# A change to a kernel

A Trainium2 kernel in Tile for eight cores. Each change is traced through the code before it is run; then its result is given, and at the end why.

## The inputs

From the reference program:

~~~python
kernel_name = 'mk_conv_preact_d1_conv_nchw256_r4_735293'
_drawn_inputs = setup_float32
def setup_float32(seed: int=0):
    np.random.seed(seed)
    _w = jnp.asarray
    def _rec_inputs():
        import jax
        import jax.numpy as jnp
        _gk = jax.random.key(0)
        x = -0.0002091 + 1 * jax.random.normal(jax.random.fold_in(_gk, 1), (32, 64, 56, 56), jnp.float32)
        return x
    x = _rec_inputs()
    def _L0_conv_setup():
        import jax, jax.numpy as jnp
        import numpy as np
        B, CIN, COUT, H, W, K, KH, KW = (32, 64, 64, 56, 56, 4, 3, 3)
        STRIDE, PAD = ((1, 1), [(1, 1), (1, 1)])
        key = jax.random.key(0)
        ks = jax.random.split(key, 8)
        s_w = 1.0 / np.sqrt(CIN * KH * KW)
        return {'x': jax.random.normal(ks[0], (B, CIN, H, W), jnp.float32), 'weight': jax.random.normal(ks[1], (K, COUT, CIN, KH, KW), jnp.float32) * s_w, 'bias': jax.random.normal(ks[2], (K, COUT), jnp.float32) * s_w, 'fc1_w': jax.random.normal(ks[3], (K, CIN), jnp.float32) / np.sqrt(CIN), 'fc1_b': jax.random.normal(ks[4], (K,), jnp.float32) * 0.01, 'fc2_w': jax.random.normal(ks[5], (K, K), jnp.float32) / np.sqrt(K), 'fc2_b': jax.random.normal(ks[6], (K,), jnp.float32) * 0.01}
    _L0_conv_all = _L0_conv_setup()
    _L0_conv_in = {k: v for k, v in _L0_conv_all.items() if k in ('weight', 'bias', 'fc1_w', 'fc1_b', 'fc2_w', 'fc2_b')}
    del _L0_conv_all
    return {'x': x, 'L0_conv_weight': _L0_conv_in['weight'], 'L0_conv_bias': _L0_conv_in['bias'], 'L0_conv_fc1_w': _L0_conv_in['fc1_w'], 'L0_conv_fc1_b': _L0_conv_in['fc1_b'], 'L0_conv_fc2_w': _L0_conv_in['fc2_w'], 'L0_conv_fc2_b': _L0_conv_in['fc2_b']}
def setup_float32(seed=0):
    import zlib
    import numpy as np
    out = dict(_drawn_inputs(seed))
    spreads = {}
    factors = {'L0_conv_bias': 3.014,
     'L0_conv_fc1_w': 8.0,
     'L0_conv_fc1_b': 8.0,
     'L0_conv_fc2_w': 8.0,
     'L0_conv_fc2_b': 8.0}
    for name, (base, spread) in spreads.items():
        noise = np.random.default_rng([zlib.crc32(name.encode()), seed]).standard_normal(out[name].shape)
        drawn = base * np.exp(spread * noise) if base else spread * noise
        out[name] = jnp.asarray(drawn.astype(out[name].dtype))
    for name, factor in factors.items():
        out[name] = (out[name] * factor).astype(out[name].dtype)
    return out
def setup_inputs():
    return {k: jnp.asarray(v).astype(jnp.bfloat16) for k, v in setup_float32(0).items()}
~~~

## The kernel

This version passes the check below.

~~~python
import numpy as np
from concourse import bass, mybir
from concourse.libnrt import ArmIdentity
from concourse.kernels.custom_comms.operand import get_peer_info
F32 = mybir.dt.float32
BF16 = mybir.dt.bfloat16
ALU = mybir.AluOpType
ACTF = mybir.ActivationFunctionType
AX = mybir.AxisListType
ET = mybir.EngineType
EPS = 1e-5
UNITS = 4
W = 56
ROWS = [[5, 7, 8, 8], [7, 7, 7, 7], [7, 7, 7, 7], [7, 7, 7, 7]]
CHUNKS = [(u, sum(rs[:i]), r) for u, rs in enumerate(ROWS) for i, r in enumerate(rs)]
TAPS = [(dy, dx) for dx in (0, -1, 1) for dy in (0, -1, 1)]
def input_shard_spec():
    return {"x": (("core_a", "core_b", "hbm"), None, None, None)}
def _consts():
    c = np.arange(128) % 64
    n = 28 * W
    g = (c[:, None] // 2 == c[None, :] // 2).astype(np.float32) / (4 * n)
    same = (c[:, None] == c[None, :]).astype(np.float32) / (2 * n)
    eye = np.eye(128, 4, dtype=np.float32)
    return np.ascontiguousarray(np.concatenate([g, same - g, eye], axis=1))
def _eye():
    c = np.arange(128) % 64
    return (c[:, None] == np.arange(64)[None, :]).astype(np.float32)
def flat(a):
    return a.rearrange("p a b -> p (a b)")
def kernel(tc, ins, outs):
    nc = tc.nc
    x, out = ins["x"], outs[0]
    w, cb = ins["L0_conv_weight"], ins["L0_conv_bias"]
    f1w, f1b = ins["L0_conv_fc1_w"], ins["L0_conv_fc1_b"]
    f2w, f2b = ins["L0_conv_fc2_w"], ins["L0_conv_fc2_b"]
    o = out.rearrange("(r u) c (h y) w -> u r h c (y w)", r=8, h=2)
    xv = x.rearrange("u c y w -> u c (y w)")
    gtab = nc.inline_tensor(_consts())
    etab = nc.inline_tensor(_eye())
    cores = {a.logical: a.pa for a in (ArmIdentity(k, n=128) for k in range(128))}
    with (
        tc.sbuf_pool(name="sb", bufs=1) as sb,
        tc.psum_pool(name="pc", bufs=3) as pc,
        tc.psum_pool(name="pa", bufs=3) as pa,
        tc.psum_pool(name="ps", bufs=1) as ps,
    ):
        xr = [sb.tile([128, 30, W], BF16, name=f"xr{u}") for u in range(UNITS)]
        xn = [sb.tile([128, 30, W], BF16, name=f"xn{u}") for u in range(UNITS)]
        kt = sb.tile([128, 260], F32, name="kt")
        eye = sb.tile([128, 64], F32, name="eye")
        wt = sb.tile([128, 2, 576], BF16, name="wt")
        row = sb.tile([1, 4, 4], BF16, name="row")
        row2 = sb.tile([1, 4], BF16, name="row2")
        rowb = sb.tile([1, 4], BF16, name="rowb")
        f1 = sb.tile([4, 64], BF16, name="f1")
        bt = sb.tile([4, 64], BF16, name="bt")
        land = [sb.tile([128, 8, r * W], BF16, name=f"land{k}") for k, (u, q, r) in enumerate(CHUNKS)]
        warm = sb.tile([128, 256], BF16, name="warm")
        gm, dm = kt[:, 0:128], kt[:, 128:256]
        class Batch:
            def __init__(s, us):
                s.us, s.n = us, len(us)
                t = lambda name, shape, dt=F32: sb.tile(shape, dt, name=f"{name}_{us[0]}")
                n = s.n
                s.P = 2
                s.st = t("st", [128, 2, n, 2] if n > 1 else [128, 2, 2])
                s.me = t("me", [128, 2, n])
                s.nv = t("nv", [128, n])
                s.d = t("d", [128, n])
                s.lnv = t("lnv", [128, n])
                s.rstd = t("rstd", [128, n])
                s.pooled = t("pooled", [64, n])
                s.lt = t("lt", [128, n, 4, 5])
                s.lg = t("lg", [128, n, 4])
                s.nmx = t("nmx", [128, n])
                s.e = t("e", [128, n, 4])
                s.s = t("s", [128, n])
                s.r = t("r", [128, n])
                s.at = t("at", [128, n, 4])
                s.ab = t("ab", [128, n, 4])
                s.am = t("am", [128, 2, n, 64], BF16)
                s.aggb = t("aggb", [128, n])
                s.wd = t("wd", [128, 9, n, 128], BF16)
                s.junk = t("junk", [128, 28, W], BF16)
                s.junk2 = t("junk2", [128, 28, W], BF16)
            def slot(s, q, i, part):
                return s.st[:, part, q : q + 1] if s.n == 1 else s.st[:, q, i, part : part + 1]
        b0, b1 = Batch([0]), Batch([1, 2, 3])
        units = {u: (b, i) for b in (b0, b1) for i, u in enumerate(b.us)}
        with tc.manual_schedule(engines={ET.PE, ET.DVE, ET.Activation, ET.SP, ET.Pool}):
            def half(u, r0, r1, engs):
                for h, eng in enumerate(engs):
                    lo, hi = (r0, r1 + (r1 == 28)) if h == 0 else (r0 - (r0 == 0), r1)
                    eng.dma_start(
                        out=flat(xr[u][64 * h : 64 * h + 64, 1 + lo : 1 + hi, :]),
                        in_=xv[u, :, (28 * h + lo) * W : (28 * h + hi) * W],
                    )
            nc.vector.memset(warm[:], 0.0)
            half(0, 0, 28, (nc.sync, nc.sync))
            nc.scalar.preload_act_table_set("natural_log_exp_and_others")
            nc.sync.dma_start(out=kt[:], in_=gtab[:])
            nc.sync.dma_start(out=row[0:1, :, :], in_=f2w.rearrange("(a j) k -> a j k", a=1))
            nc.sync.dma_start(out=f1[:], in_=f1w[:, :])
            nc.sync.dma_start(out=rowb[0:1, :], in_=f1b.rearrange("(a j) -> a j", a=1))
            nc.sync.dma_start(out=row2[0:1, :], in_=f2b.rearrange("(a j) -> a j", a=1))
            nc.sync.dma_start(out=wt[:], in_=w.rearrange("(j k) o i a b -> (k o) j (i a b)", j=2))
            nc.sync.dma_start(out=eye[:], in_=etab[:])
            nc.sync.dma_start(out=bt[:], in_=cb[:, :])
            for u in range(1, UNITS):
                half(u, 0, 28, (nc.sync, nc.sync))
            pid = nc.sync.partition_id()
            ones = sb.tile([1, 128], BF16, name="ones")
            nc.gpsimd.memset(b0.st[:], 0.0)
            for u in range(UNITS):
                nc.gpsimd.memset(xr[u][0:64, 0:1, :], 0.0)
                nc.gpsimd.memset(xr[u][64:128, 29:30, :], 0.0)
            nc.gpsimd.memset(ones[:], 1.0)
            e4 = sb.tile([4, 6], BF16, name="e4")
            for c in range(3):
                nc.gpsimd.tensor_copy(
                    e4[:, 2 * c : 2 * c + 2], kt[0:4, 256:260].rearrange("p (b a) -> p a b", b=2)[:, c % 2, :]
                )
            nc.gpsimd.memset(b1.st[:], 0.0)
            for b in (b0, b1):
                nc.gpsimd.memset(b.wd[0:64, :, :, 64:128], 0.0)
                nc.gpsimd.memset(b.wd[64:128, :, :, 0:64], 0.0)
            dummy = pa.tile([128, 512], F32, name="ag")
            def heat(count, cols):
                for _ in range(count):
                    nc.tensor.matmul(
                        dummy[:, 0:cols], warm[:, 0:128], warm[:, 0:cols], start=True, stop=True, skip_group_check=True
                    )
            def vsum(b, u, part, r0, r1):
                i = b.us.index(u)
                nc.vector.tensor_scalar(
                    flat(b.junk[:, r0:r1, :]), flat(xr[u][:, 1 + r0 : 1 + r1, :]), 1.0, 0.0, ALU.mult, ALU.add,
                    accum_out=b.slot(0, i, part),
                )
            def vsq(b, u, part, r0, r1):
                i = b.us.index(u)
                a = flat(xr[u][:, 1 + r0 : 1 + r1, :])
                nc.vector.scalar_tensor_tensor(
                    flat(b.junk[:, r0:r1, :]), a, 1.0, a, ALU.mult, ALU.mult, accum_out=b.slot(1, i, part)
                )
            def asq(b, u, part, r0, r1):
                i = b.us.index(u)
                nc.scalar.activation(
                    flat(b.junk2[:, r0:r1, :]), flat(xr[u][:, 1 + r0 : 1 + r1, :]), ACTF.Square,
                    accum_out=b.slot(1, i, part),
                )
            def moments_first(b):
                mm = lambda d, l, r, first, last: nc.tensor.matmul(d, l, r, start=first, stop=last, skip_group_check=True)
                pst = ps.tile([128, 64], F32, name="pst")
                pd = pa.tile([128, 512], F32, name="ag")
                b.pd = pd[:, 0:1]
                mm(pst[:, 0:2], gm, b.st[:, 0], True, False)
                heat(1, 128)
                mm(pst[:, 0:2], gm, b.st[:, 1], False, True)
                mm(pd[:, 0:1], dm, b.st[:, 1, 0:1], True, True)
                nc.vector.tensor_scalar(b.nv[:], pst[:, 0:1], pst[:, 0:1], pst[:, 1:2], ALU.mult, ALU.subtract)
                nc.vector.tensor_scalar(b.nv[:], b.nv[:], 0.0, EPS, ALU.min, ALU.subtract)
                nc.scalar.activation(b.lnv[:], b.nv[:], ACTF.Ln, scale=-1.0)
                nc.scalar.activation(b.rstd[:], b.lnv[:], ACTF.Exp, scale=-0.5)
                nc.vector.tensor_copy(b.me[:, 0], pst[:, 0:1])
            def moments(b):
                n, P = b.n, b.P
                pst = ps.tile([128, 64], F32, name="pst")
                pd = pa.tile([128, 512], F32, name="ag")
                nc.tensor.matmul(
                    pst[:, 0 : 2 * n * P], gm, b.st[:].rearrange("p a b c -> p (a b c)"), start=True, stop=True, skip_group_check=True
                )
                nc.tensor.matmul(
                    pd[:, 0 : n * P], dm, b.st[:, 0].rearrange("p b c -> p (b c)"), start=True, stop=True, skip_group_check=True
                )
                nc.vector.tensor_reduce(
                    b.me[:].rearrange("p a b -> p (a b)"),
                    pst[:, 0 : 2 * n * P].rearrange("p (a c) -> p a c", c=P), AX.X, ALU.add,
                )
                nc.vector.tensor_tensor(b.nv[:], b.me[:, 0], b.me[:, 0], ALU.mult)
                nc.vector.tensor_tensor(b.nv[:], b.nv[:], b.me[:, 1], ALU.subtract)
                nc.vector.tensor_scalar(b.nv[:], b.nv[:], 0.0, EPS, ALU.min, ALU.subtract)
                nc.scalar.activation(b.lnv[:], b.nv[:], ACTF.Ln, scale=-1.0)
                nc.scalar.activation(b.rstd[:], b.lnv[:], ACTF.Exp, scale=-0.5)
                nc.vector.tensor_reduce(
                    b.d[:], pd[:, 0 : n * P].rearrange("p (a c) -> p a c", c=P), AX.X, ALU.add
                )
                b.pd = b.d
            def norm(u, r0, r1):
                b, i = units[u]
                nc.vector.tensor_scalar(
                    flat(xn[u][:, r0:r1, :]), flat(xr[u][:, r0:r1, :]),
                    b.me[:, 0, i : i + 1], b.rstd[:, i : i + 1], ALU.subtract, ALU.mult,
                )
                if r0 == 0:
                    nc.vector.memset(xn[u][0:64, 0:1, :], 0.0)
                if r1 == 30:
                    nc.vector.memset(xn[u][64:128, 29:30, :], 0.0)
            def hidden(b):
                nc.vector.tensor_tensor(b.pooled[:], b.pd[0:64], b.rstd[0:64], ALU.mult)
                b.z = ps.tile([128, 64], F32, name="sp")
                for i in range(b.n):
                    zz = b.z[:, 4 * i : 4 * i + 4]
                    nc.tensor.matmul(zz, ones[:], rowb[:], start=True, stop=False, skip_group_check=True)
                    nc.tensor.matmul(
                        zz, b.pooled[:, i : i + 1].broadcast_to([64, 128]), f1T[:], start=False, stop=True, skip_group_check=True
                    )
            def logits(b):
                for i in range(b.n):
                    nc.vector.scalar_tensor_tensor(
                        b.lt[:, i, :, 0:4], b.z[:, 4 * i : 4 * i + 4].unsqueeze(1).broadcast_to([128, 4, 4]), 0.0,
                        rep[:, 0:16].rearrange("p (a b) -> p a b", b=4), ALU.max, ALU.mult,
                    )
                nc.vector.tensor_reduce(b.lg[:], b.lt[:], AX.X, ALU.add)
                nc.vector.tensor_reduce(b.nmx[:], b.lg[:], AX.X, ALU.max, negate=True)
                for i in range(b.n):
                    nc.scalar.activation(b.e[:, i], b.lg[:, i], ACTF.Exp, bias=b.nmx[:, i : i + 1])
            def fold(b):
                n = b.n
                if n == 1:
                    nc.vector.tensor_tensor(
                        b.am[:, :, 0], eye[:].unsqueeze(1).broadcast_to([128, 2, 64]),
                        b.e[:, 0, 0:2].unsqueeze(2).broadcast_to([128, 2, 64]), ALU.mult,
                    )
                nc.vector.tensor_reduce(b.s[:], b.e[:], AX.X, ALU.add)
                nc.vector.reciprocal(b.r[:], b.s[:])
                if n > 1:
                    nc.vector.tensor_tensor(b.at[:], b.e[:], b.r[:].unsqueeze(2).broadcast_to([128, n, 4]), ALU.mult)
                    for j in range(2):
                        nc.vector.tensor_tensor(
                            b.am[:, j], eye[:].unsqueeze(1).broadcast_to([128, n, 64]),
                            b.at[:, :, j : j + 1].broadcast_to([128, n, 64]), ALU.mult,
                        )
            def bias(b):
                n = b.n
                if n == 1:
                    nc.vector.scalar_tensor_tensor(b.ab[:, 0], b.e[:, 0], b.r[:], rep[:, 20:24], ALU.mult, ALU.mult, accum_out=b.aggb[:])
                else:
                    nc.vector.tensor_tensor(b.ab[:], b.at[:], rep[:, 20:24].unsqueeze(1).broadcast_to([128, n, 4]), ALU.mult)
                    nc.vector.tensor_reduce(b.aggb[:], b.ab[:], AX.X, ALU.add)
            def aggregate(b):
                n = b.n
                step = 3 if n == 1 else 2
                for t0 in range(0, 9, step):
                    m = min(step, 9 - t0)
                    ag = pa.tile([128, 512], F32, name="ag")
                    for i in range(m):
                        dy, dx = TAPS[t0 + i]
                        tap = (dy + 1) * 3 + dx + 1
                        for j in range(2):
                            lw = wt[:, j, :].rearrange("p (i t) -> p t i", t=9)[:, tap, :]
                            for h in range(2):
                                nc.tensor.matmul(
                                    ag[64 * h : 64 * h + 64, 64 * n * i : 64 * n * (i + 1)], lw,
                                    b.am[:, j].rearrange("p a b -> p (a b)"), start=(j == 0), stop=(j == 1), skip_group_check=True,
                                )
                    v = lambda h: ag[64 * h : 64 * h + 64, 0 : 64 * n * m].rearrange("p (t f) -> p t f", f=64)
                    d = lambda h: b.wd[64 * h : 64 * h + 64, t0 : t0 + m, :, 64 * h : 64 * h + 64].rearrange("p t n f -> p (t n) f")
                    for h in range(2):
                        if t0 // step % 2 == 0:
                            if n == 1:
                                nc.vector.tensor_scalar(d(h), v(h), b.r[64 * h : 64 * h + 64], None, ALU.mult)
                            else:
                                nc.vector.tensor_copy(d(h), v(h))
                        else:
                            nc.scalar.activation(d(h), v(h), ACTF.Copy, scale=b.r[64 * h : 64 * h + 64] if n == 1 else 1.0)
            accs = {}
            def conv(k):
                u, q, rows = CHUNKS[k]
                b, i = units[u]
                acc = pc.tile([128, 8, W], F32, name="acc")
                accs[k] = acc
                for n, (dy, dx) in enumerate(TAPS):
                    r0 = q + 1 + dy
                    ow = slice(max(0, -dx), W - max(0, dx))
                    iw = slice(max(0, dx), W + min(0, dx))
                    nc.tensor.matmul(
                        acc[:, 0:rows, ow], b.wd[:, n, i, :], xn[u][:, r0 : r0 + rows, iw],
                        start=(n == 0), stop=(n == 8), skip_group_check=True,
                    )
            def evac(k):
                u, q, rows = CHUNKS[k]
                b, i = units[u]
                nc.vector.scalar_tensor_tensor(
                    land[k][:, 0, :], flat(accs.pop(k)[:, 0:rows, :]), b.aggb[:, i : i + 1],
                    flat(xr[u][:, 1 + q : 1 + q + rows, :]), ALU.add, ALU.add,
                )
            heat(18, 256)
            asq(b0, 0, 1, 0, 25)
            vsq(b0, 0, 0, 25, 28)
            vsum(b0, 0, 1, 0, 28)
            moments_first(b0)
            sp = ps.tile([128, 64], F32, name="sp")
            mm = lambda d, l, r: nc.tensor.matmul(d, l, r, start=True, stop=True, skip_group_check=True)
            for h in range(2):
                for c in range(2):
                    p, a = slice(64 * h, 64 * h + 64), (c + h) % 2
                    mm(sp[p, 8 * c : 8 * c + 8], ones[:, 0:64], row[:].rearrange("p (b a) k -> p a b k", b=2)[:, a])
                    mm(sp[p, 16 + 2 * c : 18 + 2 * c], ones[:, 0:64], row2[:].rearrange("p (b a) -> p a b", b=2)[:, a])
            mm(sp[0:64, 24:28], f1[:], e4[:, 0:4].rearrange("p (a b) -> p b a", b=2))
            rep = sb.tile([128, 24], F32, name="rep")
            nc.vector.tensor_copy(rep[:, 0:20], sp[:, 0:20])
            f1T = sb.tile([64, 4], F32, name="f1T")
            nc.vector.tensor_copy(f1T[:], sp[0:64, 24:28])
            for b in (b0, b1):
                for i in range(b.n):
                    nc.gpsimd.tensor_copy(b.lt[:, i, :, 4:5], rep[:, 16:20].unsqueeze(2))
            heat(2, 128)
            hidden(b0)
            norm(0, 0, 9)
            heat(10, 128)
            logits(b0)
            norm(0, 9, 17)
            fold(b0)
            aggregate(b0)
            norm(0, 17, 30)
            sp2 = ps.tile([128, 64], F32, name="sp")
            mm(sp2[0:64, 0:4], bt[:], e4[:, 0:4])
            mm(sp2[64:128, 0:4], bt[:], e4[:, 2:6])
            conv(0)
            conv(1)
            nc.vector.tensor_copy(rep[:, 20:24], sp2[:, 0:4])
            bias(b0)
            asq(b1, 1, 0, 0, 28)
            vsum(b1, 1, 0, 0, 28)
            asq(b1, 2, 0, 0, 28)
            asq(b1, 3, 0, 0, 14)
            evac(0)
            vsum(b1, 2, 0, 0, 28)
            vsum(b1, 3, 0, 0, 28)
            evac(1)
            vsq(b1, 3, 1, 14, 28)
            conv(2)
            moments(b1)
            conv(3)
            hidden(b1)
            norm(1, 0, 30)
            logits(b1)
            evac(2)
            fold(b1)
            evac(3)
            aggregate(b1)
            bias(b1)
            for k in range(4, 16):
                conv(k)
                if k in (5, 8):
                    norm(2 if k == 5 else 3, 0, 30)
                evac(k)
        K = len(CHUNKS)
        with tc.collective(replica_groups=[list(range(8))], shared_outs=[t[:, 1:8, :] for t in land], sems=K) as cc:
            for arm in tc.SwitchCoreId([ET.Pool], n=128):
                rank = arm.logical % 8
                base = arm.logical - rank
                if rank == 0:
                    cc.wait_entry_barrier(synchronizes=[t[:, 1:8, :] for t in land])
                    arrivals = sum(
                        get_peer_info(cores[base + s], arm.pa).peer_dma_mask.bit_count() for s in range(1, 8)
                    )
                    for k in range(K):
                        cc.wait_inc(cc.sems[k], arrivals, acquire=[land[k][:, 1:8, :]])
                else:
                    to = get_peer_info(arm.pa, cores[base])
                    for k in range(K):
                        cc.remote_dma(
                            land[k][:, rank, :],
                            land[k][:, 0, :],
                            remote_sem=cc.sems[k],
                            pid=to.peer_pid,
                            routing_id=to.peer_routing_id,
                            dma_engine_mask=to.peer_dma_mask,
                        )
        with tc.If(pid == 0):
            for k, (u, q, rows) in enumerate(CHUNKS):
                f = slice(q * W, (q + rows) * W)
                for lo in (0, 1) if k == 0 else (0,):
                    for h in range(2):
                        hi = 1 if k == 0 and lo == 0 else 8
                        nc.sync.dma_start(
                            out=o[u, lo:hi, h, :, f].rearrange("r c f -> c r f"), in_=land[k][64 * h : 64 * h + 64, lo:hi, :]
                        )
~~~

## The check

Each version is built for the chip and then run in the instruction-level simulator with its race detector on. The run must end, and the outputs must be finite and agree with the reference within bounds. A version can fail by a data race, a semaphore race, a deadlock, NaN or inf, wrong values, a read of memory that it has not written, or a refusal by the build. The simulator fills memory that was never written with NaN and refuses most reads of bytes that still belong to an earlier tile. Tile gives a tile its slot at its first write; tiles of one tag take their slots in the order in which the code first writes them, while other ready work may be reordered; a deadlock over slots is found when the kernel is built.

## Change 1, to the kernel above

~~~diff
--- before.py
+++ after.py
@@ -11,7 +11,7 @@
 EPS = 1e-5
 UNITS = 4
 W = 56
-ROWS = [[5, 7, 8, 8], [7, 7, 7, 7], [7, 7, 7, 7], [7, 7, 7, 7]]
+ROWS = [[5, 9], [7, 7], [7, 7], [7, 7]]
 CHUNKS = [(u, sum(rs[:i]), r) for u, rs in enumerate(ROWS) for i, r in enumerate(rs)]
 TAPS = [(dy, dx) for dx in (0, -1, 1) for dy in (0, -1, 1)]
 def input_shard_spec():
@@ -25,7 +25,7 @@
     return np.ascontiguousarray(np.concatenate([g, same - g, eye], axis=1))
 def _eye():
     c = np.arange(128) % 64
-    return (c[:, None] == np.arange(64)[None, :]).astype(np.float32)
+    return (c[:, None] == np.arange(64)[None, :]).astype(mybir.dt.np(BF16))
 def flat(a):
     return a.rearrange("p a b -> p (a b)")
 def kernel(tc, ins, outs):
@@ -34,28 +34,29 @@
     w, cb = ins["L0_conv_weight"], ins["L0_conv_bias"]
     f1w, f1b = ins["L0_conv_fc1_w"], ins["L0_conv_fc1_b"]
     f2w, f2b = ins["L0_conv_fc2_w"], ins["L0_conv_fc2_b"]
-    o = out.rearrange("(r u) c (h y) w -> u r h c (y w)", r=8, h=2)
+    o = out.rearrange("(r u) c (h b y) w -> u r h b c (y w)", r=8, h=2, b=2)
     xv = x.rearrange("u c y w -> u c (y w)")
     gtab = nc.inline_tensor(_consts())
     etab = nc.inline_tensor(_eye())
     cores = {a.logical: a.pa for a in (ArmIdentity(k, n=128) for k in range(128))}
     with (
         tc.sbuf_pool(name="sb", bufs=1) as sb,
-        tc.psum_pool(name="pc", bufs=3) as pc,
+        tc.psum_pool(name="pc", bufs=4) as pc,
         tc.psum_pool(name="pa", bufs=3) as pa,
         tc.psum_pool(name="ps", bufs=1) as ps,
     ):
         xr = [sb.tile([128, 30, W], BF16, name=f"xr{u}") for u in range(UNITS)]
         xn = [sb.tile([128, 30, W], BF16, name=f"xn{u}") for u in range(UNITS)]
         kt = sb.tile([128, 260], F32, name="kt")
-        eye = sb.tile([128, 64], F32, name="eye")
+        eye = sb.tile([128, 64], BF16, name="eye")
         wt = sb.tile([128, 2, 576], BF16, name="wt")
+        wo = sb.tile([128, 2, 9, 64], BF16, name="wo")
         row = sb.tile([1, 4, 4], BF16, name="row")
         row2 = sb.tile([1, 4], BF16, name="row2")
         rowb = sb.tile([1, 4], BF16, name="rowb")
         f1 = sb.tile([4, 64], BF16, name="f1")
         bt = sb.tile([4, 64], BF16, name="bt")
-        land = [sb.tile([128, 8, r * W], BF16, name=f"land{k}") for k, (u, q, r) in enumerate(CHUNKS)]
+        land = [sb.tile([128, 8, 2, r * W], BF16, name=f"land{k}") for k, (u, q, r) in enumerate(CHUNKS)]
         warm = sb.tile([128, 256], BF16, name="warm")
         gm, dm = kt[:, 0:128], kt[:, 128:256]
         class Batch:
@@ -81,13 +82,13 @@
                 s.ab = t("ab", [128, n, 4])
                 s.am = t("am", [128, 2, n, 64], BF16)
                 s.aggb = t("aggb", [128, n])
-                s.wd = t("wd", [128, 9, n, 128], BF16)
+                s.wd = t("wd", [128, 9, n, 64], BF16)
                 s.junk = t("junk", [128, 28, W], BF16)
                 s.junk2 = t("junk2", [128, 28, W], BF16)
             def slot(s, q, i, part):
                 return s.st[:, part, q : q + 1] if s.n == 1 else s.st[:, q, i, part : part + 1]
-        b0, b1 = Batch([0]), Batch([1, 2, 3])
-        units = {u: (b, i) for b in (b0, b1) for i, u in enumerate(b.us)}
+        bs = b0, b1, b2 = Batch([0]), Batch([1]), Batch([2, 3])
+        units = {u: (b, i) for b in bs for i, u in enumerate(b.us)}
         with tc.manual_schedule(engines={ET.PE, ET.DVE, ET.Activation, ET.SP, ET.Pool}):
             def half(u, r0, r1, engs):
                 for h, eng in enumerate(engs):
@@ -121,11 +122,9 @@
                 nc.gpsimd.tensor_copy(
                     e4[:, 2 * c : 2 * c + 2], kt[0:4, 256:260].rearrange("p (b a) -> p a b", b=2)[:, c % 2, :]
                 )
-            nc.gpsimd.memset(b1.st[:], 0.0)
-            for b in (b0, b1):
-                nc.gpsimd.memset(b.wd[0:64, :, :, 64:128], 0.0)
-                nc.gpsimd.memset(b.wd[64:128, :, :, 0:64], 0.0)
-            dummy = pa.tile([128, 512], F32, name="ag")
+            for b in (b1, b2):
+                nc.gpsimd.memset(b.st[:], 0.0)
+            dummy = pc.tile([128, 512], F32, name="acc")
             def heat(count, cols):
                 for _ in range(count):
                     nc.tensor.matmul(
@@ -155,7 +154,6 @@
                 pd = pa.tile([128, 512], F32, name="ag")
                 b.pd = pd[:, 0:1]
                 mm(pst[:, 0:2], gm, b.st[:, 0], True, False)
-                heat(1, 128)
                 mm(pst[:, 0:2], gm, b.st[:, 1], False, True)
                 mm(pd[:, 0:1], dm, b.st[:, 1, 0:1], True, True)
                 nc.vector.tensor_scalar(b.nv[:], pst[:, 0:1], pst[:, 0:1], pst[:, 1:2], ALU.mult, ALU.subtract)
@@ -186,19 +184,23 @@
                     b.d[:], pd[:, 0 : n * P].rearrange("p (a c) -> p a c", c=P), AX.X, ALU.add
                 )
                 b.pd = b.d
-            def norm(u, r0, r1):
+            def norm(u, part):
                 b, i = units[u]
+                if part is None or part == 2:
+                    r = slice(0 if part is None else 28, 30)
+                    v = lambda t: flat(t[u][:, r, :])
+                else:
+                    v = lambda t: t[u][:, 0:28, :].rearrange("p (b r) w -> p b (r w)", b=2)[:, :, 392 * part : 392 * part + 392]
                 nc.vector.tensor_scalar(
-                    flat(xn[u][:, r0:r1, :]), flat(xr[u][:, r0:r1, :]),
-                    b.me[:, 0, i : i + 1], b.rstd[:, i : i + 1], ALU.subtract, ALU.mult,
-                )
-                if r0 == 0:
+                    v(xn), v(xr), b.me[:, 0, i : i + 1], b.rstd[:, i : i + 1], ALU.subtract, ALU.mult,
+                )
+                if part in (None, 0):
                     nc.vector.memset(xn[u][0:64, 0:1, :], 0.0)
-                if r1 == 30:
+                if part in (None, 2):
                     nc.vector.memset(xn[u][64:128, 29:30, :], 0.0)
             def hidden(b):
                 nc.vector.tensor_tensor(b.pooled[:], b.pd[0:64], b.rstd[0:64], ALU.mult)
-                b.z = ps.tile([128, 64], F32, name="sp")
+                b.z = pa.tile([128, 512], F32, name="ag")
                 for i in range(b.n):
                     zz = b.z[:, 4 * i : 4 * i + 4]
                     nc.tensor.matmul(zz, ones[:], rowb[:], start=True, stop=False, skip_group_check=True)
@@ -240,57 +242,60 @@
                     nc.vector.tensor_reduce(b.aggb[:], b.ab[:], AX.X, ALU.add)
             def aggregate(b):
                 n = b.n
-                step = 3 if n == 1 else 2
-                for t0 in range(0, 9, step):
-                    m = min(step, 9 - t0)
+                for g in range(3):
                     ag = pa.tile([128, 512], F32, name="ag")
-                    for i in range(m):
-                        dy, dx = TAPS[t0 + i]
+                    for i in range(3):
+                        dy, dx = TAPS[3 * g + i]
                         tap = (dy + 1) * 3 + dx + 1
                         for j in range(2):
-                            lw = wt[:, j, :].rearrange("p (i t) -> p t i", t=9)[:, tap, :]
                             for h in range(2):
                                 nc.tensor.matmul(
-                                    ag[64 * h : 64 * h + 64, 64 * n * i : 64 * n * (i + 1)], lw,
+                                    ag[64 * h : 64 * h + 64, 64 * n * i : 64 * n * (i + 1)], wo[:, j, tap, :],
                                     b.am[:, j].rearrange("p a b -> p (a b)"), start=(j == 0), stop=(j == 1), skip_group_check=True,
                                 )
-                    v = lambda h: ag[64 * h : 64 * h + 64, 0 : 64 * n * m].rearrange("p (t f) -> p t f", f=64)
-                    d = lambda h: b.wd[64 * h : 64 * h + 64, t0 : t0 + m, :, 64 * h : 64 * h + 64].rearrange("p t n f -> p (t n) f")
-                    for h in range(2):
-                        if t0 // step % 2 == 0:
-                            if n == 1:
-                                nc.vector.tensor_scalar(d(h), v(h), b.r[64 * h : 64 * h + 64], None, ALU.mult)
-                            else:
-                                nc.vector.tensor_copy(d(h), v(h))
-                        else:
-                            nc.scalar.activation(d(h), v(h), ACTF.Copy, scale=b.r[64 * h : 64 * h + 64] if n == 1 else 1.0)
+                    v = ag[:, 0 : 192 * n]
+                    d = b.wd[:, 3 * g : 3 * g + 3].rearrange("p t n f -> p (t n f)")
+                    scale = b.r[:] if n == 1 else 1.0
+                    if g % 2 == 0:
+                        nc.vector.tensor_scalar(d, v, scale, None, ALU.mult)
+                    else:
+                        nc.scalar.activation(d, v, ACTF.Copy, scale=scale)
             accs = {}
+            def residual(k):
+                u, q, rows = CHUNKS[k]
+                accs[k] = [pc.tile([128, 9, W], F32, name="acc") for h in range(2)]
+                for h in range(2):
+                    for b in range(2):
+                        r0 = 14 * b + q + 1
+                        nc.tensor.matmul(
+                            accs[k][h][64 * b : 64 * b + 64, 0:rows, :], eye[64 * h : 64 * h + 64, :],
+                            xr[u][64 * h : 64 * h + 64, r0 : r0 + rows, :], start=True, stop=False, skip_group_check=True,
+                        )
             def conv(k):
                 u, q, rows = CHUNKS[k]
-                b, i = units[u]
-                acc = pc.tile([128, 8, W], F32, name="acc")
-                accs[k] = acc
+                bb, i = units[u]
                 for n, (dy, dx) in enumerate(TAPS):
-                    r0 = q + 1 + dy
                     ow = slice(max(0, -dx), W - max(0, dx))
                     iw = slice(max(0, dx), W + min(0, dx))
-                    nc.tensor.matmul(
-                        acc[:, 0:rows, ow], b.wd[:, n, i, :], xn[u][:, r0 : r0 + rows, iw],
-                        start=(n == 0), stop=(n == 8), skip_group_check=True,
-                    )
+                    for h in range(2):
+                        for b in range(2):
+                            r0 = 14 * b + q + 1 + dy
+                            nc.tensor.matmul(
+                                accs[k][h][64 * b : 64 * b + 64, 0:rows, ow], bb.wd[64 * h : 64 * h + 64, n, i, :],
+                                xn[u][64 * h : 64 * h + 64, r0 : r0 + rows, iw], start=False, stop=(n == 8), skip_group_check=True,
+                            )
             def evac(k):
                 u, q, rows = CHUNKS[k]
                 b, i = units[u]
-                nc.vector.scalar_tensor_tensor(
-                    land[k][:, 0, :], flat(accs.pop(k)[:, 0:rows, :]), b.aggb[:, i : i + 1],
-                    flat(xr[u][:, 1 + q : 1 + q + rows, :]), ALU.add, ALU.add,
-                )
+                top, bottom = accs.pop(k)
+                nc.scalar.activation(land[k][:, 0, 0, :], flat(top[:, 0:rows, :]), ACTF.Identity, bias=b.aggb[:, i : i + 1])
+                nc.vector.tensor_scalar(land[k][:, 0, 1, :], flat(bottom[:, 0:rows, :]), b.aggb[:, i : i + 1], None, ALU.add)
             heat(18, 256)
             asq(b0, 0, 1, 0, 25)
             vsq(b0, 0, 0, 25, 28)
             vsum(b0, 0, 1, 0, 28)
             moments_first(b0)
-            sp = ps.tile([128, 64], F32, name="sp")
+            sp = pa.tile([128, 512], F32, name="ag")
             mm = lambda d, l, r: nc.tensor.matmul(d, l, r, start=True, stop=True, skip_group_check=True)
             for h in range(2):
                 for c in range(2):
@@ -302,68 +307,83 @@
             nc.vector.tensor_copy(rep[:, 0:20], sp[:, 0:20])
             f1T = sb.tile([64, 4], F32, name="f1T")
             nc.vector.tensor_copy(f1T[:], sp[0:64, 24:28])
-            for b in (b0, b1):
+            for b in bs:
                 for i in range(b.n):
                     nc.gpsimd.tensor_copy(b.lt[:, i, :, 4:5], rep[:, 16:20].unsqueeze(2))
-            heat(2, 128)
+            for j in range(2):
+                nc.scalar.copy(wo[:, j], wt[:, j, :].rearrange("p (i t) -> p t i", t=9))
+            heat(8, 128)
             hidden(b0)
-            norm(0, 0, 9)
-            heat(10, 128)
+            norm(0, 0)
+            heat(6, 128)
+            residual(0)
+            residual(1)
             logits(b0)
-            norm(0, 9, 17)
+            norm(0, 1)
             fold(b0)
             aggregate(b0)
-            norm(0, 17, 30)
-            sp2 = ps.tile([128, 64], F32, name="sp")
+            norm(0, 2)
+            sp2 = pa.tile([128, 512], F32, name="ag")
             mm(sp2[0:64, 0:4], bt[:], e4[:, 0:4])
             mm(sp2[64:128, 0:4], bt[:], e4[:, 2:6])
             conv(0)
-            conv(1)
             nc.vector.tensor_copy(rep[:, 20:24], sp2[:, 0:4])
             bias(b0)
-            asq(b1, 1, 0, 0, 28)
-            vsum(b1, 1, 0, 0, 28)
-            asq(b1, 2, 0, 0, 28)
-            asq(b1, 3, 0, 0, 14)
+            asq(b1, 1, 0, 0, 14)
+            conv(1)
             evac(0)
-            vsum(b1, 2, 0, 0, 28)
-            vsum(b1, 3, 0, 0, 28)
+            asq(b1, 1, 1, 14, 28)
+            vsum(b1, 1, 1, 0, 28)
+            moments_first(b1)
             evac(1)
-            vsq(b1, 3, 1, 14, 28)
-            conv(2)
-            moments(b1)
-            conv(3)
+            norm(1, None)
             hidden(b1)
-            norm(1, 0, 30)
+            residual(2)
             logits(b1)
-            evac(2)
+            asq(b2, 2, 0, 0, 28)
             fold(b1)
-            evac(3)
             aggregate(b1)
             bias(b1)
-            for k in range(4, 16):
+            vsum(b2, 2, 0, 0, 28)
+            conv(2)
+            residual(3)
+            vsum(b2, 3, 0, 0, 28)
+            evac(2)
+            conv(3)
+            asq(b2, 3, 0, 0, 28)
+            evac(3)
+            moments(b2)
+            norm(2, None)
+            hidden(b2)
+            norm(3, None)
+            residual(4)
+            logits(b2)
+            fold(b2)
+            aggregate(b2)
+            bias(b2)
+            for k in range(4, 8):
                 conv(k)
-                if k in (5, 8):
-                    norm(2 if k == 5 else 3, 0, 30)
+                if k < 7:
+                    residual(k + 1)
                 evac(k)
         K = len(CHUNKS)
-        with tc.collective(replica_groups=[list(range(8))], shared_outs=[t[:, 1:8, :] for t in land], sems=K) as cc:
+        with tc.collective(replica_groups=[list(range(8))], shared_outs=[t[:, 1:8] for t in land], sems=K) as cc:
             for arm in tc.SwitchCoreId([ET.Pool], n=128):
                 rank = arm.logical % 8
                 base = arm.logical - rank
                 if rank == 0:
-                    cc.wait_entry_barrier(synchronizes=[t[:, 1:8, :] for t in land])
+                    cc.wait_entry_barrier(synchronizes=[t[:, 1:8] for t in land])
                     arrivals = sum(
                         get_peer_info(cores[base + s], arm.pa).peer_dma_mask.bit_count() for s in range(1, 8)
                     )
                     for k in range(K):
-                        cc.wait_inc(cc.sems[k], arrivals, acquire=[land[k][:, 1:8, :]])
+                        cc.wait_inc(cc.sems[k], arrivals, acquire=[land[k][:, 1:8]])
                 else:
                     to = get_peer_info(arm.pa, cores[base])
                     for k in range(K):
                         cc.remote_dma(
-                            land[k][:, rank, :],
-                            land[k][:, 0, :],
+                            land[k][:, rank],
+                            land[k][:, 0],
                             remote_sem=cc.sems[k],
                             pid=to.peer_pid,
                             routing_id=to.peer_routing_id,
@@ -372,9 +392,10 @@
         with tc.If(pid == 0):
             for k, (u, q, rows) in enumerate(CHUNKS):
                 f = slice(q * W, (q + rows) * W)
-                for lo in (0, 1) if k == 0 else (0,):
+                for lo, hi in ((0, 1), (1, 8)) if k == 0 else ((0, 8),):
                     for h in range(2):
-                        hi = 1 if k == 0 and lo == 0 else 8
-                        nc.sync.dma_start(
-                            out=o[u, lo:hi, h, :, f].rearrange("r c f -> c r f"), in_=land[k][64 * h : 64 * h + 64, lo:hi, :]
-                        )
+                        for b in range(2):
+                            nc.sync.dma_start(
+                                out=o[u, lo:hi, h, b, :, f].rearrange("r c f -> c r f"),
+                                in_=land[k][64 * b : 64 * b + 64, lo:hi, h, :],
+                            )
~~~

### Trace

1. Hunks in order.
 - `ROWS`/`CHUNKS`: 16 chunks become 8, with (u,q,rows) = (0,0,5), (0,5,9), (1,0,7), (1,7,7), (2,0,7) and so on. A chunk now covers rows q..q+rows of each 14-row block.
 - `_eye` and tile `eye` become bf16.
 - `o` gains axis `b`. `pc` goes from 3 to 4 buffers. `wo` is new. `land` is [128,8,2,r*W].
 - `wd` loses its off-diagonal half, and its zero memsets go. There are three batches: [0], [1], [2,3].
 - `dummy` moves to tag `acc`. The heat inside `moments_first` goes.
 - `norm` takes a part. `b.z`, `sp` and `sp2` move to tag `ag`.
 - `aggregate` runs three groups from `wo`. `residual` is new, `conv` uses 64-row tiles, and `evac` is split over ACT and DVE.
 - The main order is rewritten. Collective and output indices follow the new `land`.

2. PSUM space. `pc` tag `acc` holds max(512, 9*56=504) fp32, which is one bank, times 4. `pa` tag `ag` takes 3 banks. `ps` now has only tag `pst`, 1 bank. The total is 8 of 8 banks. A matmul writes at most 504 columns, inside one bank.

3. SBUF. `land` totals 56 rows*56*2*8*2 = 100352 bytes, the same as before. The third junk pair adds 6272 bytes and `wo` 2304, while `wd` shrinks. With `xr`+`xn` at 26880 the sum is near 155 KiB, far from 208.

4. Can tag `acc` deadlock? First writes run dummy, acc0 top/bottom, acc1 top/bottom: five tiles in four slots. The fifth needs dummy free. Dummy's last use is `heat(6, 128)`, ahead of `residual(0)` on PE, and `moments_first` no longer heats, so the later batch 1 call does not touch it. `residual(2)` follows `evac(0)`, and `residual(3)` follows `evac(1)`. `residual(4)` follows `evac(3)`. In the loop at k=4, acc4 and acc5 fill four slots. At k=5 `residual(6)` comes after `evac(4)`, and at k=6 `residual(7)` after `evac(5)`. No evac waits on a later PE instruction: evac(k) needs conv(k) and `aggb`, both earlier. No cycle.

5. Tag `ag`, three slots. Order: pd0, sp, z0, g0, g1, g2, sp2, pd1, z1, g0..g2 of batch 1, pd2, z2, g0..g2 of batch 2.
 - g0 needs a slot free: sp's last read is the `f1T` copy, before.
 - g1 needs a second: pd0's last read is `b.pooled` in `hidden(b0)`, before.
 - g2 needs z0 free: read by `logits(b0)`, before `fold`.
 - sp2 takes g0's slot after its DVE copy. pd1 takes g1's after the ACT copy. z1 takes g2's.
 - Batch 1's g0 takes sp2's slot after `rep[:, 20:24]` is copied, g1 takes pd1's after `hidden(b1)`, and g2 takes z1's after `logits(b1)`.
 - pd2 and z2 wait for the batch 1 copies, and batch 2's groups follow the same pattern.
 Every release stands earlier in code, so in-order engines reach it. `pst` is freed by `b.me` writes before the next moments.

6. Cross-engine order. ACT runs g1(b0), asq(1, first half), evac(0) top, asq(1, second half), Ln/Exp(b1), evac(1) top. PE runs conv(0), conv(1), moments of b1. conv(1) needs only `wd`, xn0 and acc1, so evac(0) and the Ln both get their inputs. DVE does `bias(b0)` before evac(0). This closes.

7. Do two row tiles write one bank together? `conv` takes lhsT and rhs at partitions 64h and output at 64b. The Trainium skill's PSUM page says different column tiles may share a bank but different row tiles may not. Output goes to `accs[k][h]`, a separate tile for each h, so each row tile has its own bank; the two b values are column tiles of one bank in disjoint quadrants. The reused dummy slot was last written by 128-row matmuls several instructions earlier, in another tiling mode than the 64-row matmuls that reuse it. No collision follows.

8. Accumulation bits. `residual` writes with `start=True` per (h,b), rows*56 columns, clearing only that bank and those 64 partitions' quadrants. All nine taps have `start=False` and add. For dx=-1, `ow` = 1..56 and `iw` = 0..55; for dx=1, `ow` = 0..55 and `iw` = 1..56. No other start hits that bank while it is open, since heats are finished. In `aggregate`, i's groups open only after i-1's closed, and h uses separate quadrants. Clean.

9. Row indices. conv(0): r0 = 14b+1+dy with 5 rows reads rows 14b..14b+6. `norm` part 0 covers 392 = 7 rows from 0 and from 14, exactly 0-6 and 14-20. conv(1): rows 14b+5..14b+15, so b=1 reaches 29, written by part 2. Part 1 gives 7-13 and 21-27. The padding memsets follow parts 0 and 2; batches 1 and 2 use `norm(u, None)` over 0:30. `residual` starts at 14b+q+1, the unshifted pixel.

10. Is `wd` fully written without the memsets? `d` is `b.wd[:, 3g:3g+3]`, g=0..2, all 128 partitions and 64 columns. `ag` is written by both h over 192n columns: 384 for n=2. Layout is (t n f) on both sides. The stationary `wd[64h.., n, i, :]` is [in, out], matching. `wo` is written by two `nc.scalar.copy` calls before `aggregate`, after the `wt` load.

11. Batch 1 moments. It has n=1, so `slot` is st[:,part,q]. asq fills st[:,0,1] and st[:,1,1], vsum fills st[:,1,0], and st[:,0,0] keeps the Pool memset's 0. `pst` sums both parts; pd reads st[:,1,0:1], the full sum. Batch 2: sums and squares go to part 0 of i=0 and i=1, part 1 stays zero, and the reduction yields four values. `b.r` scaling and `lt[...,4]` are handled for every batch in `bs`; n=1 leaves `am` unnormalised and scales by `b.r[:]` at copy-out.

12. Operands. ACT Identity takes a per-partition fp32 bias and reads one PSUM bank; DVE reads the other bank. The skill lists identity among functions every table set carries. The bf16 identity and bf16 x make the residual product exact in fp32. The `etab` load is bf16 to bf16, so no HWDGE cast. `mybir.dt.np` is not printed; its name indicates the matching numpy type, and nothing shown contradicts it.

13. Output. acc[h] partition 64b+c holds half h, block b. `evac` writes `land[k][:, 0, h, :]`; the store reads `land[k][64b.., lo:hi, h, :]` into `o[u, lo:hi, h, b, :, f]`, f within 14*56. For k=0 the pairs (0,1),(1,8) cover all ranks. Both halves are written before `remote_dma` of `land[k][:, 0]`, whose shape equals `land[k][:, rank]`. Semaphores number K=8, one per chunk, on both sides.

14. Forecast. No fault was found on any hunk. The riskiest new access is the 64-row tiled accumulation into PSUM; `accs[k] = [pc.tile([128, 9, W], F32, name="acc") for h in range(2)]` closes it by giving each row tile its own bank. The remaining doubt is the builder's acceptance of the bf16 inline table and the three-dimensional remote transfer. A pass is expected.

Verdict before the run: it passes the check (chance of passing: 84 in 100).

### Result

The version passed the check.

## Why change 1 passed

A near version deadlocked:

~~~text
concourse.bass_interp.DeadlockException: Deadlock detected!
Tile acc_306 (needed by I-309, InstMatmult from kernel.py::270) is waiting for a slot of tag 'acc' (without tag= or offset=, a tile's tag is its name) of pool 'pc' (bufs=4); all of that tag's slots are held by acc_233, acc_299, acc_300, acc_305.
If the tiles on a line above must be live at the same time, raise bufs= for their tag or give some of them another tag.
Core 0, ins I-310, InstMatmult from kernel.py::270 deadlocked waiting for instruction I-309, InstMatmult from kernel.py::270 to start in instruction I-310
[cut]
~~~

From that version to this one:

~~~diff
--- before.py
+++ after.py
@@ -316,7 +316,7 @@
             hidden(b0)
             norm(0, 0)
+            heat(6, 128)
             residual(0)
             residual(1)
-            heat(4, 128)
             logits(b0)
             norm(0, 1)
@@ -334,5 +334,5 @@
             evac(0)
             asq(b1, 1, 1, 14, 28)
-            vsum(b1, 1, 0, 0, 28)
+            vsum(b1, 1, 1, 0, 28)
             moments_first(b1)
             evac(1)
~~~

The place where the change could most easily have broken is tag `acc` of pool `pc`, `bufs=4`. By code order its first five tiles are `dummy`, the two of `residual(0)` and the two of `residual(1)`. The fifth must take the slot of `dummy`, so every matmul of `heat` has to come before it on PE.

In this version `heat(6, 128)` stands directly before `residual(0)` and is the last heat; `moments_first` no longer holds one. `dummy` is therefore free when `residual(1)` opens its second tile. Later pairs open after the `evac` that frees an older pair: `residual(2)` after `evac(0)`, `residual(3)` after `evac(1)`.

The near version had `heat(4, 128)` after `residual(1)`. Its message says acc_306, needed by I-309, waits while acc_233, acc_299, acc_300 and acc_305 hold all slots. Line 270 is the matmul of `residual`, which makes two tiles and then four matmuls per call, and the numbers fit: acc_299 and acc_300 are the tiles of `residual(0)`, acc_305 and acc_306 those of `residual(1)`, I-309 is the first write of acc_306, and acc_233 is `dummy`, the only earlier tile of the tag. The heat that would end the use of `dummy` sat behind that matmul in PE's order under `manual_schedule`, and the evacs that free the others need later convolutions. The other line that differs, `vsum(b1, 1, 0, 0, 28)`, writes no tile of tag `acc` and has no part in the deadlock; it is a separate fault, since it would have left at zero the `b.st[:, 1, 0:1]` from which `moments_first` forms `pd`.

The rule comes from the message (all slots of the tag held) and from code order.

The trace in hindsight. The forecast was right. Step 4 decided it: it lists the five first writes against four slots, names `heat(6, 128)` as the last use of `dummy` and places it before `residual(0)`. The near version's message confirms that exactly this order matters. 

Recounted: 4 + 3 + 1 = 8 banks, 9*56 = 504 columns, and `land` is 56*56*2*8*2 = 100352 bytes.

Step 12 guessed at `mybir.dt.np`; the pass settles that the build accepts the bf16 table. It also settles the doubt in step 14 over the three-dimensional remote transfer, for the build and the simulator. The row-tile reasoning of step 7 is not run on a chip.

To carry over. When a scratch PSUM tile is moved into a tag whose slots other tiles will fill, count that tag's first writes in code order and check that the scratch tile's last use comes before the write that needs its slot on the same in-order engine.
